# A change to a kernel

A Trainium2 kernel in raw Bass. Each change is traced through the code before it is run; then its result is given, and at the end why.

## The inputs

From the reference program:

~~~python
kernel_name = 'mk_vit_tower_postln_d4_tok_img768_r4_233254'
~~~

The reference program's inputs, by name, type and shape:

~~~text
x: float32 [32, 3, 84, 84]
L0_tok_offset_w: float32 [512, 3, 16, 16]
L0_tok_offset_b: float32 [512]
L0_tok_dconv_w: float32 [192, 3, 16, 16]
L0_tok_bn_gamma: float32 [192]
L0_tok_bn_beta: float32 [192]
L0_attn_Wq: float32 [192, 192]
L0_attn_Wkv: float32 [192, 192]
L0_attn_Wo_ctx: float32 [192, 192]
L0_attn_bo_ctx: float32 [192]
L0_attn_Wo_lat: float32 [192, 192]
L0_attn_bo_lat: float32 [192]
L0_attn_ln_g: float32 [16]
L0_attn_ln_b: float32 [16]
L0_ffn_Wg: float32 [192, 8]
L0_ffn_W1: float32 [8, 192, 1024]
L0_ffn_W2: float32 [8, 512, 192]
L1_attn_Wq: float32 [768, 192]
L1_attn_bq: float32 [768]
L1_attn_Wk: float32 [192, 192]
L1_attn_bk: float32 [192]
L1_attn_Wv: float32 [192, 192]
L1_attn_bv: float32 [192]
L1_attn_A: float32 [16, 16]
L1_attn_id_bias: float32 [48, 16]
L1_attn_sink_scalars: float32 [48, 1, 1]
L1_attn_v_nulls: float32 [4, 192]
L1_attn_Wo: float32 [4, 192, 192]
L1_attn_bo: float32 [4, 192]
L1_ffn_Wg: float32 [8, 192]
L1_ffn_bg: float32 [8]
L1_ffn_Wqkv: float32 [576, 192]
L1_ffn_bqkv: float32 [576]
L1_ffn_Wproj: float32 [192, 192]
L1_ffn_bproj: float32 [192]
L1_ffn_A: float32 [8, 16, 192]
L1_ffn_ba: float32 [8, 16]
L1_ffn_Bm: float32 [8, 576, 16]
L1_ffn_bb: float32 [8, 576]
L2_attn_qkv_w: float32 [576, 192]
L2_attn_proj_w: float32 [192, 192]
L2_attn_proj_b: float32 [192]
L2_ffn_gate_weight: float32 [16, 192]
L2_ffn_Wg: float32 [16, 768, 192]
L2_ffn_Wu: float32 [16, 768, 192]
L2_ffn_Wd: float32 [16, 192, 768]
L2_ffn_Ws_g: float32 [384, 192]
L2_ffn_Ws_u: float32 [384, 192]
L2_ffn_Ws_d: float32 [192, 384]
L3_attn_Wq: float32 [192, 192]
L3_attn_bq: float32 [192]
L3_attn_Wk: float32 [192, 192]
L3_attn_bk: float32 [192]
L3_attn_Wv: float32 [192, 192]
L3_attn_bv: float32 [192]
L3_attn_Wp: float32 [192, 192]
L3_attn_bp: float32 [192]
L3_ffn_W_qkv: float32 [576, 192]
L3_ffn_b_qkv: float32 [576]
L3_ffn_W_gate: float32 [8, 192]
L3_ffn_b_gate: float32 [8]
L3_ffn_A: float32 [8, 16, 192]
L3_ffn_B_lora: float32 [8, 576, 16]
L3_ffn_W_proj: float32 [192, 192]
L3_ffn_b_proj: float32 [192]
~~~

## The kernel

This version passes the check below. Parts that the changes do not touch are left out, as marked.

~~~python
from contextlib import ExitStack, contextmanager
import numpy as np
# ... lines 3 to 8 stand in the diff
IMAGES, TOKENS, DIM = 32, 25, 192
HEADS, HEAD_DIM = 12, 16
QUAD = 32
IMG_PER_TILE = 4
P = QUAD * IMG_PER_TILE
TILES = IMAGES // IMG_PER_TILE
HALVES = 2
HALF = DIM // HALVES
GROUPS = HEADS // 4
# ... lines 18 to 20 left out
class Tower:
    def __init__(self, nc, ctx, ins):
        self.nc, self.ctx, self.ins = nc, ctx, ins
        self.scope, self.prefix = ctx, ""
# ... lines 25 to 27 left out
        self.moments = self.sb("moments", [P, TILES, 6])
# ... lines 29 to 31 left out
        self.identity = self.sb("identity", [P, P])
# ... lines 33 to 35 left out
    def sb(self, name, shape):
        return self.scope.enter_context(self.nc.sbuf_tensor(self.prefix + name, shape, F32))
    @contextmanager
    def scratch(self):
        outer = self.scope
        with ExitStack() as self.scope:
            yield
        self.scope = outer
# ... lines 44 to 47 left out
    def sem(self, name):
        s = self.nc.alloc_semaphore(name=self.prefix + name)
        self.sems.append(s)
        return s
    @contextmanager
    def stage(self, name):
        outer, self.sems = self.sems, []
        self.prefix = name
        with self.scratch():
            yield
        self.nc.clear_and_free_semaphores(self.sems)
        self.nc.all_engine_barrier()
        self.prefix, self.sems = "", outer
# ... lines 61 to 65 left out
        def _(pool):
            nc.gpsimd.memset(tw.identity[:], 0.0).then_inc(zeroed, 1)
            nc.gpsimd.memset(tw.eps[:], LN_EPS)
            nc.gpsimd.memset(tw.minus_half[:], -0.5)
            pool.wait_ge(zeroed, 1)
            nc.gpsimd.affine_select(out=tw.identity[:], in_=tw.identity[:], compare_op=ALU.not_equal, fill=1.0,
                                    base=0, pattern=[[-1, P]], channel_multiplier=1).then_inc(ready, 1)
            pool.wait_ge(ready, 1)
# ... lines 74 to 88 left out
        def _(act):
            act.wait_ge(aggregated, TILES)
            nc.scalar.activation(tw.rstd[:], tw.mean_var[:, :, 1:2], ACT.Sqrt, bias=tw.eps[:]).then_inc(rooted, 1)
class AttentionBuffers:
# ... lines 93 to 96 left out
    def __init__(self, tw):
        sb = tw.sb
# ... lines 99 to 101 left out
        self.hT = sb("hT", [HALF, 2, HALVES, P])
# ... lines 103 to 115 left out
        self.weights = sb("mix_weights", [P, 2, 8])
# ... lines 117 to 122 left out
        self.sem = {n: tw.sem("attn_" + n) for n in self.NAMES}
        self.cleared, v_cleared = tw.sem("attn_cleared"), tw.sem("attn_v_cleared")
# ... lines 125 to 139 left out
            def _(pool):
                nc.gpsimd.memset(self.v_heads[:], 0.0).then_inc(v_cleared, 1)
                nc.gpsimd.memset(self.kT[:], 0.0).then_inc(self.cleared, 1)
def softmax_attention(tw, b, name, kind, wqkv, wproj, bproj, bqkv=None, adapter=None, rope=None):
    nc, base = tw.nc, b.base
    s = b.sem
    scale = HEAD_DIM ** -0.5
    head_step = tw.sem(name + "_head_step")
    steps = {"biased": 0, "adapted": 0, "rope": 8, "unit": 4}[kind]
# ... lines 149 to 152 left out
        def pb(nm, shape):
            return ctx.enter_context(nc.psum_tensor(name + nm, shape, F32))
# ... lines 155 to 174 left out
        block = ctx.enter_context(nc.Block())
# ... lines 176 to 195 left out
                            mm = nc.tensor.matmul(ps_adapter, b.hT[:, p, k, :], adapter["down"][:, k, :], start=(k == 0), stop=(k == 1))
# ... lines 197 to 238 left out
                            mm = nc.tensor.matmul(ps, b.mixT[:, p, 0, :], adapter["up"][:, cols], start=False, stop="up_bias" not in adapter)
# ... lines 240 to 270 left out
            def after(ins, k):
                ins.then_inc(head_step, 1)
                dve.wait_ge(head_step, steps * t + k)
# ... lines 274 to 303 left out
            nc.vector.tensor_tensor(v, v, rope["shift"][:].unsqueeze(1).to_broadcast([P, HEADS, HEAD_DIM]), ALU.add).then_inc(s["v_ready"], 1)
        def unit_heads(dve, t, p, qk):
            def after(ins, k):
                ins.then_inc(head_step, 1)
                dve.wait_ge(head_step, steps * t + k)
# ... lines 309 to 459 left out
def attention(tw, name, kind, w, given=None):
# ... lines 461 to 464 left out
    scale = HEAD_DIM ** -0.5
# ... lines 466 to 468 left out
    ones_ready, cleared, centred = tw.sem(name + "_ones"), tw.sem(name + "_cleared"), tw.sem(name + "_centred")
    down_in_psum, mix_ready = tw.sem(name + "_down_in_psum"), tw.sem(name + "_mix_ready")
# ... lines 471 to 480 left out
        def sb(nm, shape):
            return ctx.enter_context(nc.sbuf_tensor(name + nm, shape, F32))
        def pb(nm, shape):
            return ctx.enter_context(nc.psum_tensor(name + nm, shape, F32))
# ... lines 485 to 488 left out
            hT = sb("hT", [HALF + 1, 2, HALVES, 2, P])
# ... lines 490 to 499 left out
        top = sb("top", [P, 2, HEADS])
# ... lines 501 to 510 left out
        half = P // 2
# ... lines 512 to 524 left out
        block = ctx.enter_context(nc.Block())
# ... lines 526 to 541 left out
                    mm = nc.tensor.matmul(ps_down, w["down"][0:rows, k, :], pair_tokens(f, k)[0:rows], start=(k == 0), stop=(k == 1))
# ... lines 543 to 848 left out
BRANCHES = 4
ALL_HEADS = BRANCHES * HEADS
def branch_attention(tw, name, w):
# ... lines 852 to 855 left out
    ITEMS = IMG_PER_TILE * GROUPS
    QUERIES = BRANCHES * TOKENS
    ROW = HALF + 1
# ... lines 859 to 862 left out
    kappa_ready, sinks_ready, cleared = tw.sem(name + "_kappa"), tw.sem(name + "_sinks"), tw.sem(name + "_cleared")
# ... lines 864 to 871 left out
    logged, softened, gated = tw.sem(name + "_logged"), tw.sem(name + "_softened"), tw.sem(name + "_gated")
# ... lines 873 to 875 left out
    with ExitStack() as ctx:
        def sb(nm, shape):
            return ctx.enter_context(nc.sbuf_tensor(name + nm, shape, F32))
        def pb(nm, shape):
            return ctx.enter_context(nc.psum_tensor(name + nm, shape, F32))
# ... lines 881 to 886 left out
        hT = sb("hT", [ROW, 2, HALVES, 2, P])
# ... lines 888 to 896 left out
        work = sb("work", [P, 2, ITEMS, QUERIES])
# ... lines 898 to 910 left out
        OUT_COLS = 4 * (HEAD_DIM + 1)
# ... lines 912 to 919 left out
        block = ctx.enter_context(nc.Block())
# ... lines 921 to 1226 left out
            def gate(t):
                act.wait_ge(softened, t + 1)
                nc.scalar.activation(work[:, t % 2], work[:, t % 2], ACT.Silu, scale=gate_scale).then_inc(gated, 1)
# ... lines 1230 to 1286 left out
PATCH = 16
GRID = 5
TILE_TOKENS = IMG_PER_TILE * TOKENS
KPOINTS = PATCH * PATCH
KHALVES = KPOINTS // P
CHANNELS = 3
IMAGE = 84
MARGIN = 3
WINDOW = PATCH + 2 * MARGIN
HALF_COLS = PATCH // KHALVES
WINDOW_X = HALF_COLS + 2 * MARGIN
# ... lines 1298 to 1301 left out
def offsets(tw, k, w, load_rest):
    nc, ins = tw.nc, tw.ins
    names = "patches_used conv_in_psum biased pos rel_y rel_x range turned posT rel_saved".split()
    s = {x: tw.sem("offsets_" + x) for x in names}
    loaded = [tw.sem(f"offsets_patches_loaded_{p}") for p in range(2)]
# ... lines 1307 to 1314 left out
    with tw.scratch(), nc.psum_tensor("ps_conv", [P, 2, 512], F32) as ps_conv, nc.psum_tensor("ps_turn", [P, 2, 512], F32) as ps_turn:
# ... lines 1316 to 1320 left out
            def _(sp):
                src = ins["patchesT"].rearrange("(s q) (t n) -> t q s n", q=P, n=TILE_TOKENS)
                def step(t, p, pair):
                    sp.wait_ge(s["conv_in_psum"], n(t) - 2)
                    sp.dma_start(patches[:, p], src[t]).then_inc(loaded[p], 16)
                tiles(sp, step)
                load_rest(sp)
# ... lines 1328 to 1335 left out
                def turn(t, p):
                    pe.wait_ge(s["pos"], n(t))
                    pe.wait_ge(s["posT"], n(t) - 2)
                    for h in range(KHALVES):
                        mm = nc.tensor.transpose(ps_turn[:, p, h * TILE_TOKENS:(h + 1) * TILE_TOKENS], pos[:, p, 1, h * P:(h + 1) * P],
                                                 tw.identity[0:TILE_TOKENS, 0:TILE_TOKENS])
                    mm.then_inc(s["turned"], 1)
# ... lines 1343 to 1376 left out
            def _(act):
                def step(t, p, pair):
                    act.wait_ge(s["turned"], n(t))
                    nc.scalar.copy(k.pos_xT[:, :, t, :], ps_turn[:, p, 0:KHALVES * TILE_TOKENS].rearrange("q (h n) -> q h n", h=KHALVES)).then_inc(s["posT"], 1)
                tiles(act, step)
# ... lines 1382 to 1391 left out
    nc, ins = tw.nc, tw.ins
# ... lines 1393 to 1397 left out
    moved, saved, cleared = tw.sem("places_moved"), tw.sem("places_saved"), tw.sem("samples_cleared")
# ... lines 1399 to 1406 left out
    def near_or_far(eng, step, before_far=None):
# ... lines 1408 to 1426 left out
        any_far(tw, k, clear=(hat_y, strip))
# ... lines 1428 to 1526 left out
                        nc.vector.tensor_tensor(into, into, part[:], ALU.add).then_inc(s["added"], 1)
                near_or_far(dve, step, move_places)
def any_far(tw, k, clear):
    nc = tw.nc
    reduced, compared, joined, turned, done = (tw.sem("far_" + x) for x in ("reduced", "compared", "joined", "turned", "done"))
# ... lines 1532 to 1534 left out
    with nc.psum_tensor("ps_far", [1, 512], F32) as ps, nc.Block() as block:
# ... lines 1536 to 1549 left out
        def _(pool):
            for buffer in clear:
                nc.gpsimd.memset(buffer[:], 0.0)
        @block.tensor
        def _(pe):
            pe.wait_ge(joined, 1)
            nc.tensor.transpose(ps[:, 0:TILE_TOKENS], any_row[:], tw.identity[0:TILE_TOKENS, 0:TILE_TOKENS]).then_inc(turned, 1)
def project_and_norm(tw, k, w):
# ... lines 1558 to 1562 left out
    with tw.scratch(), ExitStack() as ctx:
        ps = ctx.enter_context(nc.psum_tensor("ps_tok", [HALF, HALVES, 2, 512], F32))
        ps_y = ctx.enter_context(nc.psum_tensor("ps_tok_y", [P, 2, 512], F32))
        stats = tw.sb("tok_stats", [HALF, HALVES, 2, 6])
        moments = tw.sb("tok_moments", [HALF, HALVES, 2])
# ... lines 1568 to 1570 left out
        with nc.Block() as block:
            @block.gpsimd
            def _(pool):
                nc.gpsimd.memset(yT[:], 0.0).then_inc(s["cleared"], 1)
                nc.gpsimd.memset(tw.mean[:], 0.0)
                nc.gpsimd.memset(tw.rstd[:], 1.0)
# ... lines 1577 to 1614 left out
            def _(act):
                act.wait_ge(s["aggregated"], HALVES)
                nc.scalar.activation(rstd[:], moments[:, :, 1:2], ACT.Sqrt, bias=tw.eps[0:HALF, :]).then_inc(s["rooted"], 1)
                act.wait_ge(s["cleared"], 1)
                for o in range(HALVES):
                    act.wait_ge(s["normed"], o + 1)
                    nc.scalar.activation(yT[:, o, :, 0:TOKENS].rearrange("q i (h w) -> q h i w", h=GRID),
                                         normed[:, o, :].rearrange("q (h i w) -> q h i w", h=GRID, w=GRID), ACT.Gelu,
                                         scale=w["gamma"][:, o:o + 1], bias=w["beta"][:, o:o + 1]).then_inc(s["activated"], 1)
class Tokenizer:
    def __init__(self, tw):
        self.pos_y = tw.sb("pos_y", [TILE_TOKENS, TILES, KPOINTS])
        self.pos_xT = tw.sb("pos_xT", [P, KHALVES, TILES, TILE_TOKENS])
        self.far = tw.scope.enter_context(tw.nc.sbuf_tensor("far", [1, 1], mybir.dt.int32))
        self.range = tw.sb("range", [TILE_TOKENS, 2, TILES, 2])
        self.samples = tw.sb("samples", [P, GRID * TILES, IMG_PER_TILE * KHALVES * GRID * CHANNELS])
        self.rel_d = tw.nc.dram_tensor("places_y", (1 + COVER_Y, IMAGES * TOKENS, KPOINTS), F32, kind="Internal").ap()
# ... lines 1632 to 1636 left out
def front(tw, m, name, wg, experts):
    nc = tw.nc
    s = {k: tw.sem("front_" + k) for k in "normed hT_in_psum hT_ready gated logits_ready".split()}
    with nc.psum_tensor(name + "ps_hT", [HALF, 2, 512], F32) as ps_hT, \
            nc.psum_tensor(name + "ps_gate", [P, 512], F32) as ps_gate, nc.Block() as block:
        logits = ps_gate[:, 0:TILES * experts].rearrange("p (t e) -> p t e", t=TILES)
        @block.vector
        def _(dve):
            for t in range(TILES):
                nc.vector.tensor_scalar(m.h[:, t, :], tw.y[:, t, :], tw.mean[:, t, :], tw.rstd[:, t, :],
                                        ALU.subtract, ALU.mult).then_inc(s["normed"], 1)
            dve.wait_ge(s["gated"], TILES)
            nc.vector.tensor_copy(m.logits[:, :, 0:experts], logits).then_inc(s["logits_ready"], 1)
            dve.wait_ge(s["logits_ready"], 1)
        @block.tensor
        def _(pe):
            def turn(t):
                pe.wait_ge(s["normed"], t + 1)
                if t >= 2:
                    pe.wait_ge(s["hT_ready"], t - 1)
                for k in range(HALVES):
                    mm = nc.tensor.transpose(ps_hT[:, t % 2, k * P:(k + 1) * P], m.h[:, t, k * HALF:(k + 1) * HALF], tw.identity[:])
                mm.then_inc(s["hT_in_psum"], 1)
            turn(0)
            for t in range(TILES):
                if t + 1 < TILES:
                    turn(t + 1)
                pe.wait_ge(s["hT_ready"], t + 1)
                for k in range(HALVES):
                    mm = nc.tensor.matmul(logits[:, t, :], m.hT[0:HALF, k, t, :], wg[:, k, 0:experts], start=(k == 0), stop=(k == 1))
                mm.then_inc(s["gated"], 1)
        @block.scalar
        def _(act):
# ... lines 1670 to 1681 stand in the diff
        self.rest = sb("rest", [P, TILES, 8])
        self.cand = sb("cand", [P, TILES, 8])
        self.best = sb("best", [P, 2, TILES, 1])
        self.first = sb("first", [P, TILES, 1])
        self.total = sb("total", [P, TILES, 1])
        self.chosen = sb("chosen", [P, TILES, 2, 2, 8])
        self.countdown = sb("countdown", [P, 8])
        self.slot_rows = sb("slot_rows", [16, IMAGES, QUAD])
        self.weight_rows = sb("weight_rows", [32, IMAGES, QUAD])
        self.slot = sb("slot", [P, TILES, 16])
        self.slot_iota = sb("slot_iota", [P, 120])
# ... lines 1693 to 1699 stand in the diff
            def _(pool):
                for e in range(8):
                    nc.gpsimd.memset(self.countdown[:, e:e + 1], float(8 - e))
                nc.gpsimd.iota(self.slot_iota[:], [[1, 120]], base=0, channel_multiplier=0, allow_small_or_imprecise_dtypes=True)
                nc.gpsimd.iota(self.row_iota[:], [[0, 1]], base=0, channel_multiplier=1, allow_small_or_imprecise_dtypes=True)
                nc.gpsimd.memset(self.slot_rows[:], -1.0)
                nc.gpsimd.memset(self.weight_rows[:], 0.0).then_inc(self.const, 1)
            @block.vector
            def _(dve):
                dve.wait_ge(self.const, 1)
class RowScratch:
    def __init__(self, tw, m):
        nc, sb = tw.nc, tw.sb
        n = IMAGES * TOKENS
        m.rows = sb("rows", [32, IMAGES, TOKENS])
        m.work = sb("rows_work", [16, 2, n])
        m.top = sb("rows_top", [16, 16, 8])
        m.gt, m.eq, m.cum, m.ones = (sb("rows_" + k, [16, n]) for k in ("gt", "eq", "cum", "ones"))
        m.count = sb("rows_count", [16, 2])
        with nc.Block() as block:
            @block.gpsimd
            def _(pool):
                nc.gpsimd.memset(m.ones[:], 1.0)
class Chain:
    def __init__(self, eng, m):
        self.eng, self.m = eng, m
    def __call__(self, ins):
        ins.then_inc(self.m.step, 1)
        self.m.steps += 1
        self.eng.wait_ge(self.m.step, self.m.steps)
def pick_two(nc, m, after, scores):
    shape = [P, TILES, 8]
# ... lines 1732 to 1741 left out
def lora_gate(tw, m, name, bg):
    nc = tw.nc
    shape = [P, TILES, 8]
    shifted, exped = tw.sem(name + "_gate_shifted"), tw.sem(name + "_gate_exped")
    with nc.Block() as block:
        @block.vector
        def _(dve):
# ... lines 1749 to 1751 left out
            nc.vector.tensor_tensor(m.score[:], m.logits[:, :, 0:8], m.first[:].to_broadcast(shape), ALU.subtract).then_inc(shifted, 1)
# ... lines 1753 to 1761 left out
        def _(act):
            act.wait_ge(shifted, 1)
            nc.scalar.activation(m.score[:], m.score[:], ACT.Exp).then_inc(exped, 1)
def spread_gate(tw, m, name, biased):
    nc = tw.nc
    expanded, turned = tw.sem(name + "_expanded"), tw.sem(name + "_turned")
    RANK = P // 8
    with nc.sbuf_tensor(name + "_wide", [P, TILES, 8, RANK], F32) as wide, nc.psum_tensor(name + "_ps_spread", [P, 2, 512], F32) as ps, \
            nc.psum_tensor(name + "_ps_rows", [8, 2, 512], F32) as ps_rows, nc.Block() as block:
        @block.vector
        def _(dve):
            nc.vector.tensor_copy(wide[:], m.combine[:].unsqueeze(3).to_broadcast([P, TILES, 8, RANK])).then_inc(expanded, 1)
            nc.vector.memset(m.hT[HALF:HALF + 1, 0], 1.0)
            dve.wait_ge(turned, 1)
            nc.vector.tensor_copy(m.spread[:, 0:4, :].rearrange("p t n -> p (t n)"), ps[:, 0, :])
        @block.tensor
        def _(pe):
            pe.wait_ge(expanded, 1)
            for t in range(TILES):
                mm = nc.tensor.transpose(ps[:, t // 4, t % 4 * P:(t % 4 + 1) * P], wide[:, t].rearrange("p e r -> p (e r)"), tw.identity[:])
                if biased:
                    mm = nc.tensor.transpose(ps_rows[:, t // 4, t % 4 * P:(t % 4 + 1) * P], m.combine[:, t, :], tw.identity[:])
            mm.then_inc(turned, 1)
        @block.scalar
        def _(act):
            act.wait_ge(turned, 1)
            nc.scalar.copy(m.spread[:, 4:8, :].rearrange("p t n -> p (t n)"), ps[:, 1, :])
            if biased:
                nc.scalar.copy(m.hT[HALF:HALF + 8, 1].rearrange("q t n -> q (t n)"), ps_rows[:].rearrange("q b n -> q (b n)"))
def token_choice_rows(tw, m, name, ps):
    nc = tw.nc
    shifted, exped = tw.sem(name + "_pair_shifted"), tw.sem(name + "_pair_exped")
    turned, picked = tw.sem(name + "_turned"), tw.sem(name + "_picked")
    shape = [P, TILES, 8]
    with nc.Block() as block:
        @block.vector
        def _(dve):
# ... lines 1799 to 1808 left out
            rows_in = ps[0:32, :, 0:4 * P].rearrange("r b (i n) -> r b i n", n=QUAD)
            for c in range(2):
                half = slice(IMAGES // 2 * c, IMAGES // 2 * (c + 1))
# ... lines 1812 to 1818 left out
        def _(act):
            act.wait_ge(shifted, 1)
            nc.scalar.activation(m.first[:], m.first[:], ACT.Exp).then_inc(exped, 1)
        @block.tensor
        def _(pe):
            pe.wait_ge(picked, 1)
            for t in range(TILES):
                mm = nc.tensor.transpose(ps[0:32, t // 4, (t % 4) * P:(t % 4 + 1) * P], m.chosen[:, t, :, :, :], tw.identity[:])
            mm.then_inc(turned, 1)
def experts(tw, m, name, which, lists, capacity, hidden, w_in, w_out, weight_row, onto):
    nc = tw.nc
    n_exp = w_in.shape[0]
    ft = hidden // P
    fb = ft // 2
    C = capacity
    names = ("slots_in_psum slots_ready saved onehot gathered xT_ready up_in_psum silu gated "
             "down_in_psum down_ready returned back closed added").split()
    s = {k: tw.sem(name + "_" + k) for k in names}
    loaded = {k: [tw.sem(f"{name}_{k}_loaded_{p}") for p in range(2)] for k in ("win", "wout", "rows")}
    with ExitStack() as ctx:
        def sb(nm, shape):
            return ctx.enter_context(nc.sbuf_tensor(name + nm, shape, F32))
        def pb(nm, shape):
            return ctx.enter_context(nc.psum_tensor(name + nm, shape, F32))
        win = sb("win", [HALF, 2, HALVES, 2 * hidden])
        wout = sb("wout", [P, 2, ft, DIM])
        slot_b = sb("slot_b", [C, 2, lists, TILES * P])
        weight_b = sb("weight_b", [C, 2, lists, TILES * P])
        gather = sb("gather", [P, 2, TILES, lists * C])
        xT = sb("xT", [HALF, 2, HALVES, lists * C])
        act_gate = sb("act_gate", [P, 2, fb, lists * C])
        hid = sb("hid", [P, ft, lists * C])
        down = sb("down", [C, 2, lists, DIM])
        zeros = sb("zeros", [P, P])
        acc = pb("acc", [P, 4, 512])
        ps_x = pb("ps_x", [HALF, HALVES, lists * C])
        bank_g, bank_u = pb("bank_g", [P, 512]), pb("bank_u", [P, 512])
        ps_g = bank_g[:, 0:fb * lists * C].rearrange("p (f c) -> p f c", f=fb)
        ps_u = bank_u[:, 0:fb * lists * C].rearrange("p (f c) -> p f c", f=fb)
        ps_slots = bank_g[:, 0:TILES * 16].rearrange("p (t r) -> p t r", r=16)
        ps_d = pb("ps_d", [C, lists, DIM])
        block = ctx.enter_context(nc.Block())
# ... lines 1861 to 1869 left out
        def _(sp):
# ... lines 1871 to 1875 left out
            def load_rows(e, p):
                sp.wait_ge(s["returned"], n(e) - 2)
                for g in range(lists):
                    for scratch, dst in ((m.slot_scratch, slot_b), (m.weight_scratch, weight_b)):
                        row = scratch[which].rearrange("(g e) n -> e g n", g=lists)[e][g:g + 1, :]
# ... lines 1881 to 1891 left out
        def _(pool):
            nc.gpsimd.memset(zeros[:], 0.0).then_inc(s["slots_ready"], 1)
        @block.vector
        def _(dve):
# ... lines 1896 to 1908 left out
            def step(e, p, pair, more):
# ... lines 1910 to 1915 left out
                    nc.vector.tensor_tensor(hid[:, c * fb:(c + 1) * fb, :], act_gate[:, c, :, :], ps_u, ALU.mult).then_inc(s["gated"], 1)
                dve.wait_ge(loaded["rows"][p], 32 * lists * (pair + 1))
                for g in range(lists):
                    ins = nc.vector.scalar_tensor_tensor(out=weight_b[:, p, g, :], in0=slot_b[:, p, g, :], scalar=m.row_iota[0:C, :],
# ... lines 1920 to 1926 left out
                nc.vector.tensor_tensor(tw.y[:, t, :], acc[:, t // 2, (t % 2) * DIM:(t % 2 + 1) * DIM], onto[:, t, :], ALU.add).then_inc(s["added"], 1)
# ... lines 1928 to 1949 left out
        def _(pe):
# ... lines 1951 to 1956 left out
            def gather_tokens(e, p):
                pe.wait_ge(s["onehot"], n(e))
                pe.wait_ge(s["xT_ready"], n(e) - 1)
# ... lines 1960 to 1963 left out
                mm.then_inc(s["gathered"], 1)
            def up(e, p, c):
                pe.wait_ge(s["gated"], B + 2 * e + c)
# ... lines 1967 to 1971 left out
                mm.then_inc(s["up_in_psum"], 1)
            def return_tokens(e, p):
                pe.wait_ge(s["down_ready"], n(e))
# ... lines 1975 to 1980 left out
            def step(e, p, pair, more, before=True):
                pe.wait_ge(loaded["win"][p], 16 * (pair + 1))
                pe.wait_ge(s["xT_ready"], n(e))
# ... lines 1984 to 1989 left out
                pe.wait_ge(loaded["wout"][p], 16 * (pair + 1))
                pe.wait_ge(s["gated"], B + 2 * e + 2)
                pe.wait_ge(s["down_ready"], n(e) - 1)
                for g in range(lists):
                    for f in range(ft):
                        mm = nc.tensor.matmul(ps_d[:, g, :], hid[:, f, g * C:(g + 1) * C], wout[:, p, f, :], start=(f == 0), stop=(f == ft - 1))
                mm.then_inc(s["down_in_psum"], 1)
            gather_tokens(0, 0)
            step(0, 0, 0, True, before=False)
            experts_loop(pe, step)
            return_tokens(n_exp - 1, 1)
            for c in range(4):
# ... lines 2002 to 2011 stand in the diff
        hid = ctx.enter_context(nc.sbuf_tensor(name + "hid", [P, ft, IMAGES, QUAD], F32))
        act_gate = ctx.enter_context(nc.sbuf_tensor(name + "act_gate", [P, 2, IMAGES // 2, TOKENS], F32))
        ps_g = ctx.enter_context(nc.psum_tensor(name + "ps_g", [P, 2, 512], F32))
        ps_u = ctx.enter_context(nc.psum_tensor(name + "ps_u", [P, 2, 512], F32))
# ... lines 2016 to 2021 stand in the diff
        @block.tensor
        def _(pe):
            for i, (f, c) in enumerate(parts):
                if i >= 2:
                    pe.wait_ge(s["gated"], i - 1)
                for ps, at in ((ps_g, 0), (ps_u, hidden)):
                    for k in range(HALVES):
                        x = m.hT[0:HALF, k, :, :].rearrange("q t (j n) -> q (t j) n", n=QUAD)[:, IMAGES // 2 * c:IMAGES // 2 * (c + 1), 0:TOKENS]
                        mm = nc.tensor.matmul(ps[:, i % 2, 0:half_cols], win[:, k, at + f * P:at + (f + 1) * P], x, start=(k == 0), stop=(k == 1))
                mm.then_inc(s["up"], 1)
                if i == 0:
                    pe.wait_ge(s["sigmoided"], 1)
                    for t in range(TILES):
                        mm = nc.tensor.transpose(ps_d[0:16, t // 4, (t % 4) * P:(t % 4 + 1) * P], m.logits[:, t, :], tw.identity[:])
                    mm.then_inc(s["turned"], 1)
            pe.wait_ge(s["gated"], len(parts))
            for t in range(TILES):
# ... lines 2039 to 2041 left out
                mm.then_inc(s["down"], 1)
        @block.scalar
        def _(act):
            nc.scalar.activation(m.logits[:], m.logits[:], ACT.Sigmoid).then_inc(s["sigmoided"], 1)
            for i in range(len(parts)):
                act.wait_ge(s["up"], i + 1)
                if i >= 2:
                    act.wait_ge(s["gated"], i - 1)
                nc.scalar.activation(act_gate[:, i % 2].rearrange("p i n -> p (i n)"), ps_g[:, i % 2, 0:half_cols], ACT.Silu).then_inc(s["silu"], 1)
        @block.vector
        def _(dve):
            after = Chain(dve, m)
            dve.wait_ge(s["turned"], 1)
# ... lines 2055 to 2070 stand in the diff
                dve.wait_ge(s["silu"], i + 1)
                nc.vector.tensor_tensor(hid[:, f, IMAGES // 2 * c:IMAGES // 2 * (c + 1), 0:TOKENS], act_gate[:, i % 2],
# ... lines 2073 to 2090 stand in the diff
            dve.wait_ge(s["added"], TILES)
def build(nc, ins, out):
    with ExitStack() as ctx:
        tw = Tower(nc, ctx, ins)
        setup(tw)
        loaded = tw.sem("weights_loaded")
        pending = []
        def weight(nm, src, shape):
            t = tw.sb(nm, shape)
            pending.append((t[:], src))
# ... lines 2101 to 2107 left out
        plan = {}
        def stage_0(tw):
# ... lines 2110 to 2122 left out
            with nc.Block() as block:
                @block.sync
                def _(sp):
                    for dst, src in load:
                        sp.dma_start(dst, src).then_inc(arrived, 16)
                    sp.wait_ge(arrived, 16 * len(load))
            def load_rest(sp):
                for dst, src in pending:
                    sp.dma_start(dst, src).then_inc(loaded, 16)
            tokenizer(tw, w, load_rest)
            with nc.Block() as block:
                @block.sync
                def _(sp):
                    sp.wait_ge(loaded, 16 * len(pending))
        plan[0] = stage_0
        w2 = halves("L0_ffn_Wg")
        def stage_2(tw):
            m = MoeBuffers(tw)
            front(tw, m, "L0_ffn", w2, 8)
            with nc.psum_tensor("L0_ffn_rows", [P, 2, 512], F32) as ps, tw.scratch():
                RowScratch(tw, m)
                token_choice_rows(tw, m, "L0_ffn", ps)
            experts(tw, m, "L0_ffn", 0, 2, 120, 512, ins["L0_ffn_Win"], ins["L0_ffn_W2"], 16, m.h)
# ... lines 2146 to 2158 stand in the diff
        rope = {"cos": tw.sb("rope_cos", [P, HEAD_DIM]), "sin": tw.sb("rope_sin", [P, HEAD_DIM]), "mask": tw.sb("rope_mask", [P, TOKENS]),
                "context": tw.sb("is_context", [P, 1]), "latent": tw.sb("is_latent", [P, 1]),
                "gain": spread("L0_attn_ln_g"), "shift": spread("L0_attn_ln_b")}
        for key, src in (("cos", "rope_cos"), ("sin", "rope_sin"), ("mask", "rope_mask"), ("context", "is_context"), ("latent", "is_latent")):
            pending.append((rope[key][:], ins[src]))
        pending.append((w1[2][:], ins["L0_attn_bo"]))
        def stage_1(tw):
            b = AttentionBuffers(tw)
            softmax_attention(tw, b, "L0_attn", "rope", *w1, rope=rope)
            finish_norm(tw, "L0_attn")
        plan[1] = stage_1
        rows = PADDED_ROWS
# ... lines 2171 to 2183 left out
        plan[3] = stage_3
# ... lines 2185 to 2189 left out
        for i, l, extra in ((4, "L1_ffn", 8), (8, "L3_ffn", 0)):
            gate = halves(l + "_gate"), spread(l + "_bg")
            w = {**attention_weights(l, extra), "down_rows": (HALF + 1, HALF), "down": weight("w_" + l + "_down", ins[l + "_down"], [PADDED_ROWS, HALVES, P]),
                 "up_qk": weight("w_" + l + "_up_qk", ins[l + "_up_qk"], [P, 2 * DIM]), "up_v": weight("w_" + l + "_up_v", ins[l + "_up_v"], [P, 4, cols])}
            def stage(tw, l=l, gate=gate, w=w, extra=extra):
                m = MoeBuffers(tw)
                front(tw, m, l, gate[0], 8)
                lora_gate(tw, m, l, gate[1])
                spread_gate(tw, m, l, extra > 0)
                attention(tw, l, "adapted", w, given=m)
                finish_norm(tw, l)
            plan[i] = stage
        w5 = attention_weights("L2_attn")
        def stage_5(tw):
            attention(tw, "L2_attn", "unit", w5)
            finish_norm(tw, "L2_attn")
        plan[5] = stage_5
        w7 = attention_weights("L3_attn")
        def stage_7(tw):
            attention(tw, "L3_attn", "biased", w7)
# ... lines 2210 to 2218 stand in the diff
            def _(dve):
                for t in range(TILES):
                    nc.vector.tensor_scalar(tw.y[:, t, :], tw.y[:, t, :], tw.mean[:, t, :], tw.rstd[:, t, :],
                                            ALU.subtract, ALU.mult).then_inc(normed, 1)
            @block.sync
            def _(sp):
                sp.wait_ge(normed, TILES)
                for j in range(IMG_PER_TILE):
                    sp.dma_start(out.rearrange("(i j) n c -> j n i c", j=IMG_PER_TILE)[j],
                                 tw.y[QUAD * j:QUAD * j + TOKENS, :, :]).then_inc(stored, 16)
                sp.wait_ge(stored, 16 * IMG_PER_TILE)
def layout(x):
# ... lines 2231 to 2239 left out
    rows = padded.transpose(0, 2, 1, 3).reshape(TILES, IMG_PER_TILE, PADDED, CHANNELS, PADDED)
    o["strips"] = np.stack([rows[:, :, PATCH * g:PATCH * g + WINDOW] for g in range(GRID)])
    at = lambda i, size: slice(MARGIN + size * i, MARGIN + size * (i + 1))
# ... lines 2243 to 2246 left out
    place = np.zeros((IMG_PER_TILE, GRID, GRID, 2, PATCH, PATCH), np.float32)
# ... lines 2248 to 2250 left out
    place = o["base"].reshape(TILE_TOKENS, 2, KHALVES, P)
    o["origin"] = np.concatenate([place[:, 0, 0:1, 0], place[:, 1, :, 0]], 1) - MARGIN
    o["minus_row"] = -np.tile(np.arange(QUAD, dtype=np.float32), IMG_PER_TILE)[:, None]
    column, half = np.arange(WINDOW_X), np.arange(KHALVES)
# ... lines 2255 to 2273 left out
    def with_bias(weight, bias, extra=None):
# ... lines 2275 to 2294 left out
    slots = lambda x: x.reshape(-1, GROUPS, 4, HEAD_DIM).transpose(0, 2, 1, 3)
# ... lines 2296 to 2306 left out
    for head in range(4):
        at = slice(TOKENS, TOKENS + BRANCHES)
# ... lines 2309 to 2313 left out
    half = HEAD_DIM // 2
    pos = (np.float32(2) * np.arange(TOKENS, dtype=np.float32) / np.float32(TOKENS - 1) - np.float32(1)).astype(np.float32)
    cheb = [np.ones_like(pos), pos]
    for _ in range(2, HEAD_DIM + 1):
# ... lines 2318 to 2330 left out
    for l, g, bg, wqkv, bqkv, wp, bp, down, up in (
# ... lines 2332 to 2338 left out
        up = x(up).transpose(0, 2, 1).reshape(-1, 3 * DIM)
# ... lines 2340 to 2343 left out
    row = np.arange(P)
# ... lines 2345 to 2356 left out
def kernel(**inputs):
# ... lines 2358 to 2361 left out
    ins = {k: nc.dram_tensor("in_" + k, v.shape, mybir.dt.from_np(v.dtype), kind="ExternalInput").ap() for k, v in arrays.items()}
# ... lines 2363 to 2366 left out
~~~

## The check

Each version is built for the chip and then run in the instruction-level simulator with its race detector on. The run must end, and the outputs must be finite and agree with the reference within bounds. A version can fail by a data race, a semaphore race, a deadlock, NaN or inf, wrong values, a read of memory that it has not written, or a refusal by the build. The simulator fills memory that was never written with NaN and refuses most reads of bytes that still belong to an earlier tile. The race detector takes semaphore waits and drains, with what follows from them, as order. Queue order serves between TensorE's matmuls and transposes, except in the row-tile case below; on another engine it does not order a compute instruction's write after an earlier compute instruction's read, whatever the distance. It also counts as data races, when nothing orders them, two engines on one PSUM bank and 32-partition quadrant, reads included; two matmuls from different row tiles of one tiling mode into one bank and quadrant; and two Pool instructions in which different Q7 cores both read or both write the same 16 partitions, the cores being counted from each operand's start partition. A wait on an engine's compute instruction covers its earlier compute instructions. Most reads of SBUF or PSUM bytes last written under another tensor's name are refused, padding included.

## Change 1, to the kernel above

~~~diff
--- before.py
+++ after.py
@@ -3,6 +3,8 @@
 import concourse.bass as bass
 from concourse import mybir
 F32 = mybir.dt.float32
+U32 = mybir.dt.uint32
+TO_INTEGER = 1.5 * 2 ** 23
 ALU = mybir.AluOpType
 ACT = mybir.ActivationFunctionType
 AX_X = mybir.AxisListType.X
@@ -1670,12 +1672,16 @@
             for t in range(TILES):
                 act.wait_ge(s["hT_in_psum"], t + 1)
                 nc.scalar.copy(m.hT[0:HALF, :, t, :], ps_hT[:, t % 2, 0:HALVES * P].rearrange("q (k n) -> q k n", n=P)).then_inc(s["hT_ready"], 1)
-class MoeBuffers:
+class TokenBuffers:
     def __init__(self, tw):
+        self.h = tw.sb("h_all", [P, TILES, DIM])
+        self.hT = tw.sb("hT_all", [HALF + 8, HALVES, TILES, P])
+        self.logits = tw.sb("logits", [P, TILES, 16])
+        self.step, self.steps = tw.sem("routing_step"), 0
+class MoeBuffers(TokenBuffers):
+    def __init__(self, tw):
+        super().__init__(tw)
         nc, sb = tw.nc, tw.sb
-        self.h = sb("h_all", [P, TILES, DIM])
-        self.hT = sb("hT_all", [HALF + 8, HALVES, TILES, P])
-        self.logits = sb("logits", [P, TILES, 16])
         self.combine = sb("combine", [P, TILES, 8])
         self.spread = sb("spread", [P, TILES, P])
         self.score = sb("score", [P, TILES, 8])
@@ -1693,7 +1699,6 @@
         self.row_iota = sb("row_iota", [P, 1])
         dram = lambda nm: tw.keep(nm, lambda: nc.dram_tensor(nm, (2, 16, TILES * P), F32, kind="Internal").ap())
         self.slot_scratch, self.weight_scratch = dram("slot_scratch"), dram("weight_scratch")
-        self.step, self.steps = tw.sem("routing_step"), 0
         self.const = tw.sem("moe_constants")
         with nc.Block() as block:
             @block.gpsimd
@@ -2002,10 +2007,182 @@
                 mm = nc.tensor.matmul(acc[:, c, 0:2 * DIM], zeros[:], m.h[:, 2 * c:2 * c + 2, :].rearrange("p t n -> p (t n)"),
                                       start=False, stop=True)
             mm.then_inc(s["closed"], 1)
-def shared_ffn_and_choice(tw, m, name, win, wout, hidden, capacity):
+class ExpertWeights:
+    def __init__(self, tw, name, hidden, w_in, w_out):
+        self.name, self.hidden, self.w_in, self.w_out = name, hidden, w_in, w_out
+        self.win, self.wout, self.loaded = [], [], []
+    def grow(self, tw, sem, count):
+        for b in range(len(self.win), len(self.win) + count):
+            self.win.append(tw.sb(f"{self.name}_win{b}", [HALF, HALVES, 2 * self.hidden]))
+            self.wout.append(tw.sb(f"{self.name}_wout{b}", [P, self.hidden // P, DIM]))
+            self.loaded.append(sem(f"{self.name}_loaded{b}"))
+    def load_in(self, sp, e):
+        b = e % len(self.win)
+        sp.dma_start(self.win[b][:], self.w_in[e].rearrange("(k q) n -> q k n", q=HALF)).then_inc(self.loaded[b], 16)
+    def load_out(self, sp, e):
+        b = e % len(self.win)
+        sp.dma_start(self.wout[b][:], self.w_out[e].rearrange("(f q) n -> q f n", q=P)).then_inc(self.loaded[b], 16)
+class Choice:
+    def __init__(self, tw, name, capacity):
+        nc = tw.nc
+        rounds = -(-capacity // 8)
+        self.slots = 8 * rounds
+        scope = tw.scope.enter_context
+        self.top = tw.sb("choice_top", [16, rounds, 8])
+        self.place = scope(nc.sbuf_tensor(tw.prefix + "choice_place", [16, rounds, 8], U32))
+        self.row, self.shift = tw.sb("choice_row", [16, self.slots]), tw.sb("choice_shift", [16, self.slots])
+        self.index = scope(nc.sbuf_tensor(tw.prefix + "choice_index", [self.slots, 16], U32))
+        self.weight = tw.sb("choice_weight", [self.slots, 16])
+        self.h_rows = nc.dram_tensor(tw.prefix + "h_rows", (TILES * P, DIM), F32, kind="Internal").ap()
+        self.y_rows = nc.dram_tensor(tw.prefix + "y_rows", (TILES * P, DIM), F32, kind="Internal").ap()
+        self.h_saved = tw.sem("choice_h_saved")
+def experts_by_row(tw, name, choice, weights, capacity):
+    nc = tw.nc
+    n_exp, hidden = weights.w_in.shape[0], weights.hidden
+    ft = hidden // P
+    fb, C, RING, NB = ft // 2, capacity, 3, len(weights.win)
+    names = ("y_saved lists_turned lists_ready x_in_psum xT_ready up_in_psum silu gated "
+             "down_in_psum down_ready scattered").split()
+    s = {k: tw.sem(name + "_" + k) for k in names}
+    gathered = [tw.sem(f"{name}_gathered{b}") for b in range(RING)]
+    y_loaded = [tw.sem(f"{name}_y_loaded{c}") for c in range(4)]
+    with ExitStack() as ctx:
+        def sb(nm, shape):
+            return ctx.enter_context(nc.sbuf_tensor(name + nm, shape, F32))
+        def pb(nm):
+            return ctx.enter_context(nc.psum_tensor(name + nm, [P, 2, 512], F32))
+        x = sb("x", [C, RING, DIM])
+        xT = sb("xT", [HALF, 2, HALVES, C])
+        act_gate = sb("act_gate", [P, 2, fb, C])
+        hid = sb("hid", [P, 2, ft, C])
+        down = sb("down", [C, RING, DIM])
+        bank_x, bank_g, bank_u, bank_d = pb("bank_x"), pb("bank_g"), pb("bank_u"), pb("bank_d")
+        ps_x = bank_x[0:HALF, :, 0:HALVES * C].rearrange("q b (k c) -> q b k c", k=HALVES)
+        ps_g, ps_u = (b[:, :, 0:fb * C].rearrange("p b (f c) -> p b f c", f=fb) for b in (bank_g, bank_u))
+        ps_d = bank_d[0:C, :, 0:DIM]
+        ps_lists = bank_d[0:choice.slots, 0, 0:32].rearrange("c (k e) -> c k e", k=2)
+        rows = choice.y_rows.rearrange("(t p) n -> p t n", p=P)
+        block = ctx.enter_context(nc.Block())
+        @block.sync
+        def _(sp):
+            sp.dma_start(rows, tw.y[:]).then_inc(s["y_saved"], 16)
+            for e in range(n_exp):
+                if e >= NB:
+                    sp.wait_ge(s["up_in_psum"], 2 * (e - NB) + 2)
+                    weights.load_in(sp, e)
+                    sp.wait_ge(s["down_in_psum"], e - NB + 1)
+                    weights.load_out(sp, e)
+            sp.wait_ge(s["scattered"], 16 * n_exp)
+            for c in range(4):
+                sp.dma_start(tw.y[:, 2 * c:2 * c + 2, :], rows[:, 2 * c:2 * c + 2, :]).then_inc(y_loaded[c], 16)
+        @block.gpsimd
+        def _(pool):
+            def gather(e):
+                if e >= RING:
+                    pool.wait_ge(s["x_in_psum"], e - RING + 1)
+                nc.gpsimd.indirect_dma_start(x[:, e % RING, :], None, choice.h_rows, bass.IndirectOffsetOnAxis(choice.index[0:C, e:e + 1], 0),
+                                             bounds_check=TILES * P - 1).then_inc(gathered[e % RING], 16)
+            def scatter(e):
+                pool.wait_ge(s["down_ready"], e + 1)
+                if e:
+                    pool.wait_ge(s["scattered"], 16 * e)
+                nc.gpsimd.indirect_dma_start(choice.y_rows, bass.IndirectOffsetOnAxis(choice.index[0:C, e:e + 1], 0), down[:, e % RING, :], None,
+                                             bounds_check=TILES * P - 1, compute_op=ALU.add).then_inc(s["scattered"], 16)
+            pool.wait_ge(s["lists_ready"], 1)
+            pool.wait_ge(choice.h_saved, 16)
+            for e in range(RING):
+                gather(e)
+            pool.wait_ge(s["y_saved"], 16)
+            for e in range(n_exp):
+                scatter(e)
+                if e + RING < n_exp:
+                    gather(e + RING)
+        @block.tensor
+        def _(pe):
+            def turn(e):
+                pe.wait_ge(gathered[e % RING], 16 * (e // RING + 1))
+                if e >= 2:
+                    pe.wait_ge(s["xT_ready"], e - 1)
+                for k in range(HALVES):
+                    mm = nc.tensor.transpose(ps_x[:, e % 2, k, :], x[:, e % RING, k * HALF:(k + 1) * HALF], tw.identity[0:C, 0:C])
+                mm.then_inc(s["x_in_psum"], 1)
+            def up(e, c):
+                i = 2 * e + c
+                if i >= 2:
+                    pe.wait_ge(s["gated"], i - 1)
+                for f in range(fb):
+                    for ps, at in ((ps_g, 0), (ps_u, hidden)):
+                        o = at + (c * fb + f) * P
+                        for k in range(HALVES):
+                            mm = nc.tensor.matmul(ps[:, c, f, :], weights.win[e % NB][:, k, o:o + P], xT[:, e % 2, k, :], start=(k == 0), stop=(k == 1))
+                mm.then_inc(s["up_in_psum"], 1)
+            def project_down(e):
+                pe.wait_ge(s["gated"], 2 * e + 2)
+                if e >= 2:
+                    pe.wait_ge(s["down_ready"], e - 1)
+                for f in range(ft):
+                    mm = nc.tensor.matmul(ps_d[:, e % 2, :], hid[:, e % 2, f, :], weights.wout[e % NB][:, f, :], start=(f == 0), stop=(f == ft - 1))
+                mm.then_inc(s["down_in_psum"], 1)
+            nc.tensor.transpose(ps_lists[:, 0, :], choice.row[:], tw.identity[0:16, 0:16])
+            nc.tensor.transpose(ps_lists[:, 1, :], choice.top[:].rearrange("e r k -> e (r k)"), tw.identity[0:16, 0:16]).then_inc(s["lists_turned"], 1)
+            pe.wait_ge(s["lists_ready"], 2)
+            turn(0)
+            for e in range(n_exp):
+                pe.wait_ge(weights.loaded[e % NB], 32 * (e // NB + 1))
+                pe.wait_ge(s["xT_ready"], e + 1)
+                up(e, 0)
+                if e:
+                    project_down(e - 1)
+                if e + 1 < n_exp:
+                    turn(e + 1)
+                up(e, 1)
+            project_down(n_exp - 1)
+        @block.vector
+        def _(dve):
+            dve.wait_ge(s["lists_turned"], 1)
+            nc.vector.tensor_scalar(choice.index[:], ps_lists[:, 0, :], 0.25, None, ALU.add).then_inc(s["lists_ready"], 1)
+            nc.vector.tensor_copy(choice.weight[:], ps_lists[:, 1, :]).then_inc(s["lists_ready"], 1)
+            for e in range(n_exp):
+                for c in range(2):
+                    dve.wait_ge(s["silu"], 2 * e + c + 1)
+                    if e >= 2:
+                        dve.wait_ge(s["down_in_psum"], e - 1)
+                    nc.vector.tensor_tensor(hid[:, e % 2, c * fb:(c + 1) * fb, :], act_gate[:, c], ps_u[:, c], ALU.mult).then_inc(s["gated"], 1)
+            for t in range(TILES):
+                dve.wait_ge(y_loaded[t // 2], 16)
+                nc.vector.bn_stats(tw.moments[:, t, :], tw.y[:, t, :])
+        @block.scalar
+        def _(act):
+            def store_x(e):
+                act.wait_ge(s["x_in_psum"], e + 1)
+                if e >= 2:
+                    act.wait_ge(s["up_in_psum"], 2 * e - 2)
+                nc.scalar.copy(xT[:, e % 2], ps_x[:, e % 2]).then_inc(s["xT_ready"], 1)
+            def gate(e, c):
+                i = 2 * e + c
+                act.wait_ge(s["up_in_psum"], i + 1)
+                if i >= 2:
+                    act.wait_ge(s["gated"], i - 1)
+                nc.scalar.activation(act_gate[:, c], ps_g[:, c], ACT.Silu).then_inc(s["silu"], 1)
+            def store_down(e):
+                act.wait_ge(s["down_in_psum"], e + 1)
+                act.wait_ge(s["lists_ready"], 2)
+                if e >= RING:
+                    act.wait_ge(s["scattered"], 16 * (e - RING + 1))
+                nc.scalar.activation(down[:, e % RING, :], ps_d[:, e % 2, :], ACT.Copy, scale=choice.weight[0:C, e:e + 1]).then_inc(s["down_ready"], 1)
+            store_x(0)
+            for e in range(n_exp):
+                gate(e, 0)
+                if e:
+                    store_down(e - 1)
+                if e + 1 < n_exp:
+                    store_x(e + 1)
+                gate(e, 1)
+            store_down(n_exp - 1)
+def shared_ffn_and_choice(tw, m, name, win, wout, hidden, capacity, choice):
     nc = tw.nc
     ft = hidden // P
-    names = "cleared up silu gated down added sigmoided turned".split()
+    names = "cleared up silu gated down added sigmoided turned placed".split()
     s = {k: tw.sem(name + "_" + k) for k in names}
     half_cols = IMAGES // 2 * TOKENS
     with ExitStack() as ctx:
@@ -2016,6 +2193,9 @@
         ps_d = ctx.enter_context(nc.psum_tensor(name + "ps_d", [P, 4, 512], F32))
         block = ctx.enter_context(nc.Block())
         parts = [(f, c) for f in range(ft) for c in range(2)]
+        @block.sync
+        def _(sp):
+            sp.dma_start(choice.h_rows.rearrange("(t p) n -> p t n", p=P), m.h[:]).then_inc(choice.h_saved, 16)
         @block.gpsimd
         def _(pool):
             nc.gpsimd.memset(hid[:], 0.0).then_inc(s["cleared"], 1)
@@ -2055,16 +2235,16 @@
             rows_in = ps_d[0:16, 0:2, 0:4 * P].rearrange("r b (i n) -> r b i n", n=QUAD)
             for c in range(2):
                 half = slice(IMAGES // 2 * c, IMAGES // 2 * (c + 1))
-                after(nc.vector.tensor_copy(m.rows[0:16, half, :], rows_in[:, c, :, 0:TOKENS]))
-                after(nc.vector.tensor_copy(m.weight_rows[0:16, half, :], rows_in[:, c, :, :]))
-            score = m.rows[0:16].rearrange("r i n -> r (i n)")
+                after(nc.vector.tensor_copy(choice.rows[:, half, :], rows_in[:, c, :, 0:TOKENS]))
+            score = choice.rows.rearrange("r i n -> r (i n)")
             rounds = -(-capacity // 8)
             def rank(some):
                 for r in some:
-                    x = score if r == 0 else m.work[:, (r - 1) % 2, :]
-                    after(nc.vector.max(m.top[:, r, :], x))
+                    x = score if r == 0 else choice.work[:, (r - 1) % 2, :]
+                    after(nc.vector.max(choice.top[:, r, :], x))
+                    nc.vector.max_index(choice.place[:, r, :], choice.top[:, r, :], x).then_inc(s["placed"], 1)
                     if r < rounds - 1:
-                        after(nc.vector.match_replace(m.work[:, r % 2, :], m.top[:, r, :], x, -1.0))
+                        after(nc.vector.match_replace(choice.work[:, r % 2, :], choice.top[:, r, :], x, -1.0))
             in_part = rounds // len(parts)
             dve.wait_ge(s["cleared"], 1)
             for i, (f, c) in enumerate(parts):
@@ -2073,18 +2253,12 @@
                                         ps_u[:, i % 2, 0:half_cols].rearrange("p (i n) -> p i n", n=TOKENS), ALU.mult).then_inc(s["gated"], 1)
                 rank(range(i * in_part, (i + 1) * in_part))
             rank(range(len(parts) * in_part, rounds))
-            least = m.top[:, rounds - 1, (capacity - 1) % 8:(capacity - 1) % 8 + 1]
-            after(nc.vector.tensor_scalar(m.gt[:], score, least, None, ALU.is_gt))
-            after(nc.vector.tensor_reduce(m.count[:, 0:1], m.gt[:], AX_X, ALU.add))
-            after(nc.vector.tensor_scalar(m.count[:, 1:2], m.count[:, 0:1], -1.0, float(capacity), ALU.mult, ALU.add))
-            after(nc.vector.tensor_scalar(m.eq[:], score, least, None, ALU.is_equal))
-            after(nc.vector.tensor_tensor_scan(m.cum[:], m.ones[:], m.eq[:], 0.0, ALU.mult, ALU.add))
-            after(nc.vector.scalar_tensor_tensor(out=m.eq[:], in0=m.cum[:], scalar=m.count[:, 1:2], in1=m.eq[:],
-                                                 op0=ALU.is_le, op1=ALU.mult))
-            after(nc.vector.tensor_tensor(m.gt[:], m.gt[:], m.eq[:], ALU.add))
-            after(nc.vector.tensor_tensor_scan(m.cum[:], m.ones[:], m.gt[:], 0.0, ALU.mult, ALU.add))
-            after(nc.vector.tensor_tensor(m.cum[:], m.cum[:], m.gt[:], ALU.mult))
-            after(nc.vector.tensor_scalar(m.slot_rows[:, :, 0:TOKENS], m.cum[:].rearrange("r (i n) -> r i n", n=TOKENS), 1.0, None, ALU.subtract))
+            dve.wait_ge(s["placed"], rounds)
+            after(nc.vector.tensor_copy(choice.row[:], choice.place[:].rearrange("e r k -> e (r k)")))
+            after(nc.vector.tensor_scalar(choice.shift[:], choice.row[:], 1.0 / TOKENS, 0.5 / TOKENS - 0.5, ALU.mult, ALU.add))
+            after(nc.vector.tensor_scalar(choice.shift[:], choice.shift[:], TO_INTEGER, None, ALU.add))
+            after(nc.vector.tensor_scalar(choice.shift[:], choice.shift[:], TO_INTEGER, float(QUAD - TOKENS), ALU.subtract, ALU.mult))
+            after(nc.vector.tensor_tensor(choice.row[:], choice.row[:], choice.shift[:], ALU.add))
             for t in range(TILES):
                 dve.wait_ge(s["down"], 2 * (t // 2) + 2)
                 nc.vector.tensor_tensor(tw.y[:, t, :], ps_d[:, t // 2, (t % 2) * DIM:(t % 2 + 1) * DIM], m.h[:, t, :], ALU.add).then_inc(s["added"], 1)
@@ -2146,13 +2320,23 @@
             finish_norm(tw, "L0_ffn")
         plan[2] = stage_2
         w6 = halves("L2_ffn_gate"), halves("L2_ffn_shared_in"), weight("w_shared_out", ins["L2_ffn_shared_out"].rearrange("(f q) n -> q f n", q=P), [P, 3, DIM])
+        weights6 = ExpertWeights(tw, "L2_ffn", 768, ins["L2_ffn_Win"], ins["L2_ffn_Wout"])
+        outer_sem = lambda nm: nc.alloc_semaphore(name=nm)
         def stage_6(tw):
-            m = MoeBuffers(tw)
+            m = TokenBuffers(tw)
             front(tw, m, "L2_ffn", w6[0], 16)
+            weights6.grow(tw, outer_sem, 2)
+            with nc.Block() as block:
+                @block.sync
+                def _(sp):
+                    for e in (3, 4):
+                        weights6.load_in(sp, e)
+                        weights6.load_out(sp, e)
+            choice = Choice(tw, "L2_ffn", 100)
             with tw.scratch():
-                RowScratch(tw, m)
-                shared_ffn_and_choice(tw, m, "L2_shared", w6[1], w6[2], 384, 100)
-            experts(tw, m, "L2_ffn", 1, 1, 100, 768, ins["L2_ffn_Win"], ins["L2_ffn_Wout"], 0, tw.y)
+                choice.rows, choice.work = tw.sb("choice_rows", [16, IMAGES, TOKENS]), tw.sb("choice_work", [16, 2, IMAGES * TOKENS])
+                shared_ffn_and_choice(tw, m, "L2_shared", w6[1], w6[2], 384, 100, choice)
+            experts_by_row(tw, "L2_ffn", choice, weights6, 100)
             finish_norm(tw, "L2_ffn")
         plan[6] = stage_6
         w1 = halves("L0_attn_Wqkv"), halves("L0_attn_Wo"), tw.sb("w_L0_attn_bo", [P, DIM])
@@ -2210,9 +2394,23 @@
             finish_norm(tw, "L3_attn")
         plan[7] = stage_7
         pending.append((tw.is_pad[:], ins["is_pad"]))
-        for i, stage in sorted(plan.items()):
+        for i in range(4):
             with tw.stage(f"stage{i}_"):
-                stage(tw)
+                plan[i](tw)
+        with tw.scratch():
+            weights6.grow(tw, outer_sem, 3)
+            with nc.Block() as block:
+                @block.sync
+                def _(sp):
+                    for e in range(3):
+                        weights6.load_in(sp, e)
+                        weights6.load_out(sp, e)
+            for i in range(4, 7):
+                with tw.stage(f"stage{i}_"):
+                    plan[i](tw)
+        for i in range(7, 9):
+            with tw.stage(f"stage{i}_"):
+                plan[i](tw)
         normed, stored = tw.sem("result_normed"), tw.sem("result_stored")
         with nc.Block() as block:
             @block.vector
~~~

### Trace

1. Hunks in order.
- Constants `U32`, `TO_INTEGER`.
- `TokenBuffers` takes h, hT, logits and `step` out of `MoeBuffers`.
- `ExpertWeights`: rings win/wout, one `loaded` semaphore per slot.
- `Choice`: top, place, row, shift, index, weight, DRAM `h_rows`/`y_rows`, `h_saved`.
- `experts_by_row`: x, xT, act_gate, hid, down; four PSUM tensors of two banks; indirect gather and scatter-add.
- `shared_ffn_and_choice`: saves h, adds `max_index`/`placed`, drops slot-row arithmetic.
- `stage_6` uses these. The driver loads experts 0-2 before stage 4.

2. Weight ring. The first `grow` gives len 3, so `b = e % len(self.win)` maps 0,1,2 to slots 0,1,2. In stage 6 `grow(...,2)` gives len 5 before e=3,4 load, giving slots 3,4. `NB`=5, and PE waits `loaded[e % NB]` for `32 * (e // NB + 1)`: e=0 needs 32, e=5 needs 64, e=15 needs 128. Each expert adds 16+16. Reload e=5 waits `up_in_psum` 2, both ups of expert 0, and `down_in_psum` 1. For e=15 these are 22 and 11, covering expert 10. PE had passed its 32·k wait before those increments, so the increments cannot mix. Semaphores come from `nc.alloc_semaphore` outside `tw.sems`, so no stage end clears them in flight.

3. Names and scopes. Slots 0-2 sit in the `tw.scratch()` enclosing stages 4-6; slots 3-4 live in stage 6 and are consumed there. Their earlier bytes belonged to closed stages with `all_engine_barrier` behind them. Every DMA into them is waited for by PE before the first read.

4. Space. win is 2·1536·4 = 12288 bytes and wout 6·192·4 = 4608, so 16896 per slot and 50688 for three. Stage 6 at its widest holds about 84.5 KB of ring, 15 KB of TokenBuffers and roughly 25 KB of shared-FFN scratch. Stage 2's printed buffers come to about 116 KB, so stage 6 is of similar size. Stages 4 and 5 gain 50 KB over a total whose lines are left out; it cannot be formed. This stays a risk, not a finding.

5. PSUM. `pb` makes [P,2,512] four times: 8 banks, the whole memory. The tensors of `front` and of the shared FFN are in closed scopes. ps_g uses 3·100 = 300 columns per bank, ps_x 200, ps_d 192. Groups in one bank are finished in turn; a new start clears bits, not data, and finished groups add no more.

6. Ranking. Round r: `max` awaited, `max_index` reads x and increments `placed`, `match_replace` writes work[r%2] and is awaited. Could round r+1's replace, writing work[(r+1)%2] = work[(r-1)%2], race with `max_index` r reading it? The awaited replace of round r comes after that `max_index` on the same engine, and a wait covers earlier instructions. The last round has no replace, but `dve.wait_ge(s["placed"], rounds)` (13) closes it. Six parts of two rounds plus round 12 make 13.

7. Index arithmetic. The place is 25i+n. `1.0 / TOKENS` with `0.5 / TOKENS - 0.5` gives i + (n+0.5)/25 - 0.5, between i-0.48 and i+0.48. Adding 1.5·2^23 in its own instruction rounds to i; subtracting and multiplying by 7 gives 7i. The row is 32i+n. With i=4t+j, row = 128t+32j+n, matching "(t p)". Place 799 gives 31·7+799 = 1016, within 1023. The +0.25 before uint32 survives either truncation or rounding. Equal scores within one max-8 are unlikely in 800 fp32 sigmoids.

8. List turn. The [16,104] row transposes to [104,16] in bank_d bank 0. DVE waits `lists_turned`, writes index (count 1), then weight (count 2). Pool needs 1; both increments are by DVE in order, index first. PE waits 2 before anything more, so `project_down(0)` does not overlap the reads. ACT's `store_down` waits 2 for weight.

9. Gather and DRAM. `h_saved` 16 is waited by pool before gather 0; all 1024 rows are written. gather(3) waits `x_in_psum` 1, then PE waits `gathered[0]` 32. gather(15) waits 13. Gather descriptors read index after `lists_ready`.

10. Scatter. The Trainium skill's DMA page warns that nothing holds the bytes between an accumulating DMA's read and its write, and that repeated destinations lose additions. Scatter e waits `16 * e` on `scattered`, so each finishes before the next; the first follows `y_saved` 16. Rows within one expert differ by step 6. Accumulation is issued from GpSimd, as required. SP waits 256 before reading back, and that chain also orders the write of tw.y after the first save's read.

11. PE/ACT/DVE ring. up(e,c), i=2e+c, waits `gated` i-1: gate i-2 has read that bank, and its silu went before. Middle trip e=7: up(7,0) waits 13, project_down(6) waits gated 14 and down_ready 5, turn(8) waits xT_ready 7. ACT's store_x(8) waits up_in_psum 14, both ups of expert 6. hid at e waits down_in_psum e-1, the down of e-2. `down[e%3]` waits scattered 16(e-2), covering scatter e-3. All WARs carry waits.

12. Deadlock? PE at e=2 calls turn(3), needing gather(3), issued after scatter(0). That needs store_down(0), in ACT's trip 1, needing project_down(0), in PE's trip 1. For trip e the chain goes back to trip e-1 always. ACT at trip 4 stores down 3, needing scatter 0 only. The last trip has no turn; project_down(15) and store_down(15) follow. No cycle.

13. Readback. `y_loaded[t // 2]` 16 guards bn_stats into tw.moments. Four semaphores, one DMA each. The Block end precedes `finish_norm`, whose lines are left out.

14. Operand rules. DVE reads PSUM as its single tensor input; uint32 goes to SBUF. Copy with a [100,1] scale on ACT is within what the skill describes. `choice.rows.rearrange` is called on a tensor without `[:]`; the programming model shows `tensor.rearrange`, so no refusal is shown.

15. Removed waits. The dropped slot arithmetic carried only its own chain; its buffers are unused in stage 6. The dropped `const` wait guarded constants that TokenBuffers does not have.

16. Weighing. No printed line yields a race, hang or wrong row. The riskiest new access is the scatter-add into `y_rows`, closed by `pool.wait_ge(s["scattered"], 16 * e)` and `y_saved`. Remaining doubt is space in stages 4-5 and builder acceptance. The forecast is a pass.

Verdict before the run: it passes the check (chance of passing: 79 in 100).

### Result

The version passed the check. It also gave the right result on a Trainium2 chip.

## Why change 1 passed

A near version failed with a semaphore race:

~~~text
SemaphoreRace: PE (I-9223) waits for semaphore $127 stage6_L2_ffn_gathered >= 16, which can be met by Pool (I-9078) (incremented it to 16) and also by Pool (I-9084) (incremented it to 48): on hardware the wait may pass after either.
~~~

From that version to this one:

~~~diff
--- before.py
+++ after.py
@@ -5,5 +5,5 @@
 F32 = mybir.dt.float32
 U32 = mybir.dt.uint32
-TO_INTEGER = float(2 ** 23)
+TO_INTEGER = 1.5 * 2 ** 23
 ALU = mybir.AluOpType
 ACT = mybir.ActivationFunctionType
@@ -2042,7 +2042,9 @@
     ft = hidden // P
     fb, C, RING, NB = ft // 2, capacity, 3, len(weights.win)
-    names = ("y_saved lists_turned lists_ready gathered x_in_psum xT_ready up_in_psum silu gated "
-             "down_in_psum down_ready scattered y_loaded").split()
+    names = ("y_saved lists_turned lists_ready x_in_psum xT_ready up_in_psum silu gated "
+             "down_in_psum down_ready scattered").split()
     s = {k: tw.sem(name + "_" + k) for k in names}
+    gathered = [tw.sem(f"{name}_gathered{b}") for b in range(RING)]
+    y_loaded = [tw.sem(f"{name}_y_loaded{c}") for c in range(4)]
     with ExitStack() as ctx:
         def sb(nm, shape):
@@ -2073,5 +2075,5 @@
             sp.wait_ge(s["scattered"], 16 * n_exp)
             for c in range(4):
-                sp.dma_start(tw.y[:, 2 * c:2 * c + 2, :], rows[:, 2 * c:2 * c + 2, :]).then_inc(s["y_loaded"], 16)
+                sp.dma_start(tw.y[:, 2 * c:2 * c + 2, :], rows[:, 2 * c:2 * c + 2, :]).then_inc(y_loaded[c], 16)
         @block.gpsimd
         def _(pool):
@@ -2080,5 +2082,5 @@
                     pool.wait_ge(s["x_in_psum"], e - RING + 1)
                 nc.gpsimd.indirect_dma_start(x[:, e % RING, :], None, choice.h_rows, bass.IndirectOffsetOnAxis(choice.index[0:C, e:e + 1], 0),
-                                             bounds_check=TILES * P - 1).then_inc(s["gathered"], 16)
+                                             bounds_check=TILES * P - 1).then_inc(gathered[e % RING], 16)
             def scatter(e):
                 pool.wait_ge(s["down_ready"], e + 1)
@@ -2099,5 +2101,5 @@
         def _(pe):
             def turn(e):
-                pe.wait_ge(s["gathered"], 16 * (e + 1))
+                pe.wait_ge(gathered[e % RING], 16 * (e // RING + 1))
                 if e >= 2:
                     pe.wait_ge(s["xT_ready"], e - 1)
@@ -2148,5 +2150,5 @@
                     nc.vector.tensor_tensor(hid[:, e % 2, c * fb:(c + 1) * fb, :], act_gate[:, c], ps_u[:, c], ALU.mult).then_inc(s["gated"], 1)
             for t in range(TILES):
-                dve.wait_ge(s["y_loaded"], 64)
+                dve.wait_ge(y_loaded[t // 2], 16)
                 nc.vector.bn_stats(tw.moments[:, t, :], tw.y[:, t, :])
         @block.scalar
~~~

The easiest place to break was the start of the gather ring. `for e in range(RING): gather(e)` puts three indirect DMAs in flight with nothing ordering their completions. Each now increments its own `gathered[e % RING]`, and `turn(e)` waits for `16 * (e // RING + 1)` on it.

Reuse is ordered too. `gather(3)` waits for `x_in_psum` 1, which PE raises only after its wait for 16 on `gathered[0]`. So the increments towards 32 cannot meet the first wait. `gather(15)` waits for 13, after `turn(12)` on the same slot.

In the near version all gathers incremented `s["gathered"]`, and `turn(0)` waited for 16. The message names that wait and two Pool instructions, one taking the semaphore to 16 and one to 48. They are likely gathers 0 and 2, since 48 is three times 16.

The rule that decides it comes from the message: one wait that different unordered increments can meet is a race. The Trainium skill's DMA page gives the chip side: a DMA's 16 increments come from engines that finish independently, so two in flight on one semaphore can fill each other's count. PE could then transpose `x` rows that had not landed. That harm was not run on a chip.

The trace in hindsight. The forecast was right. Step 9 came closest to deciding it: `gather(3)` waits for `x_in_psum` 1, PE then needs `gathered[0]` at 32, and `gather(15)` waits for 13. These numbers recount correctly. It did not ask whether the first three gathers could meet each other's waits, and step 16 named the scatter-add as the riskiest access, so the deciding per-slot semaphores were used but not argued.

Step 4 left the space of stages 4 and 5 open because of left-out lines; the accepted build settles it. Step 14's doubt about `choice.rows.rearrange` is settled too. Step 7 guessed that equal scores are "unlikely"; the run shows only that its inputs gave right values. Step 13 left `finish_norm` unseen.

To carry over. When a change issues several DMAs ahead into a ring, check that each slot in flight that is waited for singly has its own semaphore, and that a slot's next DMA is issued only after the consumer's wait on the previous one has passed, or after the previous one has completed.
